# A change to a kernel

A Trainium2 kernel in Tile for eight cores. Each change is traced through the code before it is run; then its result is given, and at the end why.

## The inputs

From the reference program:

~~~python
kernel_name = 'mk_adaln_d1_jaxref_r8_e18a4b'
~~~

The reference program's inputs, by name, type and shape, before any split over the cores:

~~~text
L0_attn_x: bfloat16 [2, 1024, 256]
L0_attn_Wq: bfloat16 [256, 256]
L0_attn_Wk: bfloat16 [256, 256]
L0_attn_Wv: bfloat16 [256, 256]
L0_attn_Wg1: bfloat16 [256, 16]
L0_attn_Wg2: bfloat16 [16, 256]
L0_attn_bg2: bfloat16 [256]
L0_attn_Wgate: bfloat16 [256, 256]
L0_attn_norm_w: bfloat16 [16]
L0_attn_Wo: bfloat16 [256, 256]
L0_ffn_gate_w: bfloat16 [8, 256]
L0_ffn_expert_fc1: bfloat16 [8, 176, 256]
L0_ffn_expert_fc2: bfloat16 [8, 176, 256]
L0_ffn_expert_proj: bfloat16 [8, 256, 176]
L0_ffn_shared_fc1: bfloat16 [704, 256]
L0_ffn_shared_fc2: bfloat16 [704, 256]
L0_ffn_shared_proj: bfloat16 [256, 704]
L0_ffn_shared_gate_w: bfloat16 [1, 256]
L0_c: bfloat16 [2, 256]
L0_wmod: bfloat16 [256, 1536]
~~~

## The kernel

This version passes the check below.

~~~python
import numpy as np
from concourse import bass, mybir
AF = mybir.ActivationFunctionType
ALU = mybir.AluOpType
AX = mybir.AxisListType
BF = mybir.dt.bfloat16
F32 = mybir.dt.float32
GROUPS = [list(range(8))]
EPS = 1e-5
C_ID = 0
C_U = 128
C_X0 = 256
C_X1 = 264
C_SU = 272
C_S1 = 400
C_BK = 528
C_RP = 656
C_CM = 784
C_ME = 848
C_N = 850
def _tables():
    p = np.arange(128)
    c = np.zeros((128, C_N), np.float32)
    c[:, C_ID:C_ID + 128] = np.eye(128)
    sc = -1.0 / 16.0
    for j in range(128):
        c[:, C_U + j] = sc * ((p // 64 == j // 64) & (p % 64 > 0) & (p <= j))
        c[:, C_SU + j] = sc * (p > j)
        c[:, C_S1 + j] = sc
        c[:, C_BK + j] = (p // 16 == j // 16) / 16.0
        c[:, C_RP + j] = p == j % 16
    for t, base in ((0, C_X0), (1, C_X1)):
        g = t * 128 + p
        for k in range(4):
            hi = 64 * (k + 1)
            c[:, base + k] = sc * ((g > 64 * k) & ((g <= hi) if k < 3 else (g < 256)))
            c[:, base + 4 + k] = sc * (g <= 64 * k)
    for l in range(64):
        c[:, C_CM + l] = (p % 64) <= l
    c[:, C_ME] = 0.25 * ((p // 16) % 2 == 0)
    c[:, C_ME + 1] = 0.25 * ((p // 16) % 2 == 1)
    return c
def input_shard_spec():
    e = ("core_a", "core_b", "hbm")
    return {
        "L0_attn_x": ("core_a", ("core_b", "hbm"), None),
        "L0_c": ("core_a", None),
        "L0_ffn_expert_fc1": (e, None, None),
        "L0_ffn_expert_fc2": (e, None, None),
        "L0_ffn_expert_proj": (e, None, None),
    }
def kernel(tc, ins, outs):
    import ml_dtypes
    nc = tc.nc
    out = outs[0]
    ctab = _tables()
    ctab_d = nc.inline_tensor(ctab.astype(ml_dtypes.bfloat16), name="ctab")
    V, S, T, G = nc.vector, nc.scalar, nc.tensor, nc.gpsimd
    ET = mybir.EngineType
    with tc.sbuf_pool(name="sb", bufs=1) as sb, tc.psum_pool(name="ps", bufs=6) as pp, \
            tc.psum_pool(name="pso", bufs=1) as po, tc.sbuf_pool(name="wk", bufs=4) as wk, \
            tc.tile_pool(name="dram", bufs=1, space=bass.MemoryType.DRAM) as dp, \
            tc.manual_schedule(engines={ET.PE, ET.Activation, ET.DVE, ET.Pool, ET.SP}):
        def ps(shape, name, dt=F32):
            return pp.tile(shape, dt, name=name, tag="ps")
        def sbt(shape, name, dt=BF):
            return sb.tile(shape, dt, name=name)
        mine = [sbt([128, 768], f"mine{i}") for i in range(2)]
        W = [sbt([128, 8, 768], f"W{i}") for i in range(2)]
        st = sbt([128, 66], "st", F32)
        ST = sbt([128, 8, 66], "ST", F32)
        yt = [sbt([128, 256], "y0"), sbt([128, 128], "y1a"), sbt([128, 128], "y1b")]
        YT = [sbt([128, 8, 256], f"Y{t}") for t in range(2)]
        with tc.collective(replica_groups=GROUPS, shared_outs=[W[0][:], W[1][:], ST[:], YT[0][:], YT[1][:]], sems=6) as cc:
            D = nc.sync
            ct = sbt([128, C_N], "ct")
            xd = ins["L0_attn_x"][0]
            x = sbt([128, 2, 256], "x")
            D.dma_start(out=x[:], in_=xd.rearrange("(t p) c -> p t c", p=128))
            cT = sbt([128, 2], "cT")
            S.dma_start(out=cT[:], in_=ins["L0_c"][0].rearrange("(p k) -> p k", k=2))
            wm = sbt([128, 2, 1536], "wm")
            wmd = ins["L0_wmod"].rearrange("(p k) n -> p k n", k=2)
            def wload(key, name, eng=D):
                t = sbt([128, 2, 256], name)
                eng.dma_start(out=t[:], in_=ins[key].rearrange("(k p) n -> p k n", p=128))
                return t
            D.dma_start(out=wm[:, :, 0:512], in_=wmd[:, :, 0:512])
            D.dma_start(out=ct[:, 0:272], in_=ctab_d[:, 0:272])
            wg1 = sbt([128, 2, 16], "wg1")
            S.dma_start(out=wg1[:], in_=ins["L0_attn_Wg1"].rearrange("(k p) n -> p k n", p=128))
            S.preload_act_table_set("natural_log_exp_and_others")
            wg2 = sbt([16, 256], "wg2")
            D.dma_start(out=wg2[:], in_=ins["L0_attn_Wg2"][:, :])
            bg2 = sbt([1, 256], "bg2")
            D.dma_start(out=bg2[:], in_=ins["L0_attn_bg2"][:].unsqueeze(0))
            wk_ = wload("L0_attn_Wk", "wk_")
            wv = wload("L0_attn_Wv", "wv")
            wq = wload("L0_attn_Wq", "wq")
            D.dma_start(out=ct[:, 272:C_N], in_=ctab_d[:, 272:C_N])
            D.dma_start(out=wm[:, :, 512:768], in_=wmd[:, :, 512:768])
            fA = sbt([128, 2, 256], "fA")
            fB = sbt([128, 2, 256], "fB")
            pAB = sbt([128, 2, 256], "pAB")
            e1, e2 = ins["L0_ffn_expert_fc1"][0], ins["L0_ffn_expert_fc2"][0]
            D.dma_start(out=pAB[:, :, 0:176], in_=ins["L0_ffn_expert_proj"][0].rearrange("(k p) f -> p k f", p=128))
            D.dma_start(out=fA[:, 0, :], in_=e1[0:128, :])
            D.dma_start(out=fA[:, 1, :], in_=e2[0:128, :])
            wgate = wload("L0_attn_Wgate", "wgate")
            D.dma_start(out=fB[0:48, 0, :], in_=e1[128:176, :])
            D.dma_start(out=fB[0:48, 1, :], in_=e2[128:176, :])
            wo = wload("L0_attn_Wo", "wo")
            D.dma_start(out=wm[:, :, 768:1536], in_=wmd[:, :, 768:1536])
            xr = sbt([128, 2, 256], "xr")
            for t in range(2):
                D.dma_start(out=xr[64 * t:64 * t + 64], in_=xd[128 * t:128 * t + 128].rearrange("(u l) c -> l u c", u=2))
            vt = sbt([128, 2, 256], "vt")
            Vd = sbt([128, 2, 256], "Vd")
            V2 = sbt([128, 4, 2, 640], "V2")
            Tq = sbt([128, 4, 66], "Tq", F32)
            G.memset(V2[:, 2:4], 0.0)
            G.memset(Tq[:, 0], 0.0)
            Sr = sbt([128, 7, 2, 32], "Sr")
            G.memset(Sr[:, 6], 0.0)
            pid = G.partition_id()
            G.dma_start(out=fB[48:128, 0, :], in_=ins["L0_ffn_shared_fc1"][bass.ds(pid * 80, 80), :])
            G.dma_start(out=fB[48:128, 1, :], in_=ins["L0_ffn_shared_fc2"][bass.ds(pid * 80, 80), :])
            G.dma_start(out=pAB[:, :, 176:256], in_=ins["L0_ffn_shared_proj"][:, bass.ds(pid * 80, 80)].rearrange("(k p) f -> p k f", p=128))
            fH = sbt([64, 2, 256], "fH")
            G.dma_start(out=fH[:, 0, :], in_=ins["L0_ffn_shared_fc1"][640:704, :])
            G.dma_start(out=fH[:, 1, :], in_=ins["L0_ffn_shared_fc2"][640:704, :])
            pH = sbt([128, 2, 64], "pH")
            G.dma_start(out=pH[:], in_=ins["L0_ffn_shared_proj"][:, 640:704].rearrange("(k p) f -> p k f", p=128))
            nw = sbt([16, 1], "nw")
            G.dma_start(out=nw[:], in_=ins["L0_attn_norm_w"][:].unsqueeze(1))
            gw = sbt([9, 256], "gw")
            G.dma_start(out=gw[0:8, :], in_=ins["L0_ffn_gate_w"][:, :])
            G.dma_start(out=gw[8:9, :], in_=ins["L0_ffn_shared_gate_w"][:, :])
            idn = ct[:, C_ID:C_ID + 128]
            dm = sbt([128, 512], "dm")
            V.memset(dm[:], 0.0)
            eps = sbt([128, 1], "eps", F32)
            V.memset(eps[:], EPS)
            mhalf = sbt([128, 1], "mhalf", F32)
            V.memset(mhalf[:], -0.5)
            c40 = sbt([128, 1], "c40", F32)
            V.memset(c40[:], 40.0)
            nrow = sbt([1, 128], "nrow")
            V.memset(nrow[:], -1.0)
            onf = sbt([128, 128], "onf", F32)
            V.memset(onf[:], 1.0 / 256.0)
            V.memset(V2[:, 0:2], 0.0)
            gbase = G.snap((pid // 4) * 4)
            gquart = G.snap(pid % 4)
            PD = po.tile([128, 512], F32, name="PD", tag="O0")
            def dummy(n, N=512, to=None):
                to = ps([128, 512], "PE") if to is None else to
                for _ in range(n):
                    T.matmul(to[:, 0:N], dm[:, 0:128], dm[:, 0:N], start=True, stop=True)
            dummy(6, to=PD)
            dummy(2, to=PD)
            bs = sbt([128, 2, 6], "bs", F32)
            mv = sbt([128, 2, 2], "mv", F32)
            ce = sbt([128, 2], "ce", F32)
            S.activation(ce[:], cT[:], AF.Exp, scale=-1.0)
            for t in range(2):
                V.bn_stats(out=bs[:, t, :], in_=x[:, t, :])
            for t in range(2):
                V.bn_aggr(out=mv[:, t, :], in_=bs[:, t, :])
            ln1 = sbt([128, 2], "ln1", F32)
            rs1 = sbt([128, 2], "rs1", F32)
            S.activation(ln1[:], mv[:, :, 1], AF.Ln, bias=eps[:])
            S.activation(rs1[:], ln1[:], AF.Exp, scale=-0.5)
            wgp = ps([16, 2, 128], "wgp", BF)
            for k in range(2):
                T.transpose(wgp[:, k, :], wg1[:, k, :], idn)
            wg1T = sbt([16, 2, 128], "wg1T")
            S.activation(wg1T[:], wgp[:], AF.Copy, scale=-1.0)
            V.tensor_scalar(out=ce[:], in0=ce[:], scalar1=1.0, scalar2=None, op0=ALU.add)
            V.reciprocal(out=ce[:], in_=ce[:])
            sT = sbt([128, 2], "sT")
            V.tensor_tensor(out=sT[:], in0=ce[:], in1=cT[:], op=ALU.mult)
            xn = sbt([128, 2, 256], "xn")
            for t in range(2):
                V.tensor_scalar(out=xn[:, t, :], in0=x[:, t, :], scalar1=mv[:, t, 0:1], scalar2=rs1[:, t:t + 1], op0=ALU.subtract, op1=ALU.mult)
            me = sbt([128, 2], "me", F32)
            G.tensor_copy(out=me[:], in_=ct[:, C_ME:C_ME + 2])
            sTb = sbt([128, 2, 128], "sTb")
            G.tensor_copy(out=sTb[:], in_=sT[:].unsqueeze(2).to_broadcast([128, 2, 128]))
            def modcol(b0, name):
                m = ps([128, 4], "pm")
                for j in range(4):
                    for k in range(2):
                        T.matmul(m[:, j:j + 1], wm[:, k, b0 + 128 * j:b0 + 128 * j + 128], sT[:, k:k + 1], start=(k == 0), stop=(k == 1))
                o = sbt([128, 4], name, F32)
                V.tensor_copy(out=o[:, 0:2], in_=m[:, 0:2])
                V.tensor_scalar(out=o[:, 2:4], in0=m[:, 2:4], scalar1=1.0, scalar2=None, op0=ALU.add)
                return o
            m1 = modcol(0, "m1")
            xT = ps([128, 2, 256], "xT", BF)
            for t in range(2):
                for k in range(2):
                    T.transpose(xT[:, k, t * 128:t * 128 + 128], xn[:, t, k * 128:k * 128 + 128], idn)
            wgf = ps([128, 2, 256], "wgf")
            for k in range(2):
                T.matmul(wgf[:, k, :], wg1T[:, k, :], wg2[:], start=True, stop=True)
            Wg = sbt([128, 2, 256], "Wg")
            for k in range(2):
                S.copy(out=Wg[:, k, :], in_=wgf[:, k, :])
            nz = [ps([128, 256], f"nz{t}") for t in range(2)]
            for t in range(2):
                T.matmul(nz[t][:], nrow[:], bg2[:], start=True, stop=False)
            hT = sbt([128, 2, 256], "hT")
            for k in range(2):
                V.tensor_scalar(out=hT[:, k, :], in0=xT[:, k, :], scalar1=m1[:, 2 + k:3 + k], scalar2=m1[:, k:k + 1], op0=ALU.mult, op1=ALU.add)
            for t in range(2):
                for k in range(2):
                    T.matmul(nz[t][:], hT[:, k, t * 128:t * 128 + 128], Wg[:, k, :], start=False, stop=(k == 1))
            xq = po.tile([128, 2, 256], BF, name="xq", tag="O1")
            for t in range(2):
                for k in range(2):
                    T.transpose(xq[:, k].rearrange("p (u t l) -> p t u l", u=2, t=2)[:, t], x[:, t, k * 128:k * 128 + 128], idn)
            xTr = sbt([128, 2, 256], "xTr")
            uu = sbt([128, 2, 256], "uu", F32)
            sp = sbt([128, 2, 256], "sp")
            for t in range(2):
                V.tensor_scalar(out=uu[:, t, :], in0=nz[t][:], scalar1=40.0, scalar2=None, op0=ALU.min)
            V.tensor_copy(out=xTr[:], in_=xq[:])
            for t in range(2):
                S.activation(uu[:, t, :], uu[:, t, :], AF.Exp)
            for t in range(2):
                S.activation(uu[:, t, :], uu[:, t, :], AF.Ln, bias=1.0)
            ga_s = sbt([128, 2, 256], "ga_s", F32)
            ga_a = sbt([128, 2, 256], "ga_a", F32)
            gax = sbt([128, 2, 256], "gax", F32)
            def ga_mm(i):
                gm = ps([128, 256], f"gm{i}")
                b0 = (512, 1280)[i]
                for k in range(2):
                    T.matmul(gm[:], sTb[:, k, :], wm[:, k, b0:b0 + 256], start=(k == 0), stop=(k == 1))
                return gm
            def ga_abs(i, gm):
                S.activation(ga_a[:, i, :], gm[:], AF.Abs, scale=2.0)
            def ga_mul(i, gm):
                V.tensor_scalar(out=ga_s[:, i, :], in0=gm[:], scalar1=0.0, scalar2=0.5, op0=ALU.is_ge, op1=ALU.subtract)
                V.scalar_tensor_tensor(out=gax[:, i, :], in0=ga_a[:, i, :], scalar=0.5, in1=ga_s[:, i, :], op0=ALU.max, op1=ALU.mult)
            kt = ps([128, 2, 256], "kt")
            for t in range(2):
                for k in range(2):
                    T.matmul(kt[:, t, :], hT[:, k, t * 128:t * 128 + 128], wk_[:, k, :], start=(k == 0), stop=(k == 1))
            vp = ps([128, 2, 256], "vp")
            for t in range(2):
                for k in range(2):
                    T.matmul(vp[:, t, :], hT[:, k, t * 128:t * 128 + 128], wv[:, k, :], start=(k == 0), stop=(k == 1))
            kT = po.tile([128, 2, 256], F32, name="kT", tag="O0")
            for m in range(2):
                for k in range(2):
                    T.matmul(kT[:, m, :], wk_[:, k, m * 128:m * 128 + 128], hT[:, k, :], start=(k == 0), stop=(k == 1))
            gm0 = ga_mm(0)
            tA = ps([128, 768], "tA", BF)
            for i in range(2):
                for k in range(2):
                    T.transpose(tA[:, (2 * i + k) * 128:(2 * i + k) * 128 + 128], fA[:, i, k * 128:k * 128 + 128], idn)
            for k in range(2):
                T.transpose(tA[:, 512 + 128 * k:640 + 128 * k], pAB[:, k, 0:128], idn)
            for t in range(2):
                V.tensor_tensor(out=sp[:, t, :], in0=uu[:, t, :], in1=nz[t][:], op=ALU.max)
            S.copy(out=vt[:], in_=vp[:])
            for e in range(2):
                D.dma_start(out=Vd[64 * e:64 * e + 64], in_=vt[64 - 64 * e:128 - 64 * e])
            ga_abs(0, gm0)
            V.tensor_scalar(out=ga_s[:, 0, :], in0=gm0[:], scalar1=0.0, scalar2=0.5, op0=ALU.is_ge, op1=ALU.subtract)
            V.tensor_copy(out=mine[0][:], in_=tA[:])
            def v2(src, x):
                for e in range(2):
                    P = slice(64 * e, 64 * e + 64)
                    for t in range(2):
                        G.tensor_copy(out=V2[P, 2 * t + (e ^ x)].rearrange("p k (r q) -> p k r q", q=160)[:, :, :, 16 * e:16 * e + 16],
                                      in_=src[P, t].rearrange("p (k r e v) -> p k r e v", k=2, e=2, v=16)[:, :, :, e, :])
            v2(vt, 0)
            G.tensor_scalar(out=ga_a[:, 0, :], in0=ga_a[:, 0, :], scalar1=0.5, scalar2=None, op0=ALU.max)
            G.tensor_tensor(out=gax[:, 0, :], in0=ga_a[:, 0, :], in1=ga_s[:, 0, :], op=ALU.mult)
            H = ps([128, 2, 256], "H")
            T.matmul(H[:, 0, :], ct[:, C_SU:C_SU + 128], sp[:, 0, :], start=True, stop=False)
            T.matmul(H[:, 0, :], ct[:, C_S1:C_S1 + 128], sp[:, 1, :], start=False, stop=True)
            T.matmul(H[:, 1, :], ct[:, C_SU:C_SU + 128], sp[:, 1, :], start=True, stop=True)
            gt = [ps([128, 264], f"gt{k}") for k in range(2)]
            Mp = ps([128, 68], "Mp")
            def gt_mm(k):
                for t in range(2):
                    T.matmul(gt[k][:, t * 128:t * 128 + 128], sp[:, t, k * 128:k * 128 + 128], ct[:, C_U:C_U + 128], start=True, stop=True)
                for t in range(2):
                    cx = C_X0 if t == 0 else C_X1
                    T.matmul(gt[k][:, 256:264], sp[:, t, k * 128:k * 128 + 128], ct[:, cx:cx + 8], start=(t == 0), stop=(t == 1))
            gt_mm(0)
            gt_mm(1)
            for k in range(2):
                for t in range(2):
                    T.matmul(Mp[:, 64 + k:65 + k], sp[:, t, k * 128:k * 128 + 128], ct[:, C_S1:C_S1 + 1], start=(t == 0), stop=(t == 1))
            T.matmul(Mp[:, 66:67], ct[0:16, C_RP:C_RP + 128], nw[:], start=True, stop=True)
            qT = po.tile([128, 2, 256], F32, name="qT", tag="O1")
            for m in range(2):
                for k in range(2):
                    T.matmul(qT[:, m, :], wq[:, k, m * 128:m * 128 + 128], hT[:, k, :], start=(k == 0), stop=(k == 1))
            eH = sbt([128, 2, 256], "eH", F32)
            Ke = sbt([128, 2, 256], "Ke")
            for t in range(2):
                S.activation(eH[:, t, :], H[:, t, :], AF.Exp)
            for t in range(2):
                V.tensor_tensor(out=Ke[:, t, :], in0=kt[:, t, :], in1=eH[:, t, :], op=ALU.mult)
            eN = sbt([128, 2, 256], "eN", F32)
            eG = sbt([128, 2, 264], "eG", F32)
            nwf = sbt([128, 1], "nwf", F32)
            Kh = sbt([128, 2, 256], "Kh")
            Kz = sbt([128, 2, 4, 2, 64], "Kz")
            Qh = sbt([128, 2, 256], "Qh")
            for k in range(2):
                S.activation(eN[:, k, :], gt[k][:, 0:256], AF.Exp, scale=-1.0)
            S.activation(st[:, 64:66], Mp[:, 64:66], AF.Exp)
            V.tensor_copy(out=nwf[:], in_=Mp[:, 66:67])
            for k in range(2):
                for t in range(2):
                    for r in range(4):
                        c0 = k * 128 + 32 * r
                        T.matmul(Mp[32 * r:32 * r + 32, 32 * k:32 * k + 32], Ke[:, t, c0:c0 + 32], vt[:, t, c0:c0 + 32], start=(t == 0), stop=(t == 1))
            tB = ps([128, 768], "tB", BF)
            for i in range(2):
                for k in range(2):
                    T.transpose(tB[:, (2 * i + k) * 128:(2 * i + k) * 128 + 128], fB[:, i, k * 128:k * 128 + 128], idn)
            for k in range(2):
                T.transpose(tB[:, 512 + 128 * k:640 + 128 * k], pAB[:, k, 128:256], idn)
            for k in range(2):
                S.activation(eG[:, k, :], gt[k][:], AF.Exp)
            S.copy(out=mine[1][:], in_=tB[:])
            for k in range(2):
                V.tensor_tensor(out=Kh[:, k, :], in0=kT[:, k, :], in1=eN[:, k, :], op=ALU.mult)
            V.tensor_tensor(out=st[:, 0:64].rearrange("p (k e v) -> p k e v", k=2, e=2), in0=Mp[:, 0:64].rearrange("p (k e v) -> p k e v", k=2, e=2),
                            in1=me[:].unsqueeze(1).unsqueeze(3).to_broadcast([128, 2, 2, 16]), op=ALU.mult)
            for e in range(2):
                V.tensor_scalar(out=Kz[:, :, :, e, :], in0=Kh[:].rearrange("p k (c l) -> p k c l", c=4), scalar1=me[:, e:e + 1], scalar2=None, op0=ALU.mult)
            for k in range(2):
                V.tensor_tensor(out=Qh[:, k, :], in0=qT[:, k, :], in1=eG[:, k, 0:256], op=ALU.mult)
            fc = sbt([128, 6, 2, 2], "fc", F32)
            meb = me[:].unsqueeze(1).unsqueeze(1)
            for n0, c in ((0, 0), (3, 1), (5, 2)):
                G.tensor_tensor(out=fc[:, n0:n0 + 1], in0=eG[:, :, 256 + c:257 + c].rearrange("p k c -> p c k").unsqueeze(3).to_broadcast([128, 1, 2, 2]),
                                in1=meb.to_broadcast([128, 1, 2, 2]), op=ALU.mult)
            incS = cc.remote_dma_broadcast_einops(ST[:], st[:], remote_sem=cc.sems[1], repeat="R p f -> S p R f")
            incA = cc.remote_dma_broadcast_einops(W[0][:], mine[0][:], remote_sem=cc.sems[0], repeat="R p f -> S p R f")
            for n, p, c in ((1, 0, 1), (4, 3, 2), (2, 1, 2)):
                G.tensor_tensor(out=fc[:, n:n + 1], in0=fc[:, p:p + 1], in1=eG[:, :, 256 + c:257 + c].rearrange("p k c -> p c k").unsqueeze(3).to_broadcast([128, 1, 2, 2]), op=ALU.mult)
            incB = cc.remote_dma_broadcast_einops(W[1][:], mine[1][:], remote_sem=cc.sems[2], repeat="R p f -> S p R f")
            v2(Vd, 1)
            kp = ps([128, 2, 256], "kp", BF)
            KV1 = ps([128, 192], "KV1")
            m2p = KV1[:, 128:160]
            for j in range(4):
                for k in range(2):
                    T.matmul(m2p[:, j:j + 1], wm[:, k, 768 + 128 * j:896 + 128 * j], sT[:, k:k + 1], start=(k == 0), stop=(k == 1))
            for k in range(2):
                if k == 1:
                    for m in range(2):
                        T.matmul(m2p[:, 4 + 9 * m:13 + 9 * m], gw[:, m * 128:m * 128 + 128], idn[0:9, 0:9], start=True, stop=True)
                for t in range(2):
                    T.transpose(kp[:, t, k * 128:k * 128 + 128], Kh[:, k, t * 128:t * 128 + 128], idn)
            Kt = sbt([128, 2, 256], "Kt")
            S.copy(out=Kt[:], in_=kp[:])
            gp = ps([128, 2, 256], "gp")
            for m in range(2):
                for k in range(2):
                    T.matmul(gp[:, m, :], wgate[:, k, m * 128:m * 128 + 128], hT[:, k, :], start=(k == 0), stop=(k == 1))
            PQ = ps([128, 512], "PE")
            dummy(1, to=PQ)
            gl = sbt([128, 2, 256], "gl")
            ge = sbt([128, 2, 256], "ge", F32)
            gb_ = sbt([128, 2, 256], "gb_")
            S.activation(ge[:], gp[:], AF.Relu, bias=c40[:])
            S.activation(gl[:], gp[:], AF.Copy, scale=nwf[:])
            KV = [po.tile([128, 2, 2, 32], F32, name="KV0", tag="O0"), KV1[:, 0:128].rearrange("p (t k f) -> p t k f", t=2, k=2)]
            for t in range(2):
                for k in range(2):
                    for cp in range(2):
                        if t + cp == 2:
                            continue
                        P = slice(64 * cp, 64 * cp + 64)
                        for r in range(4):
                            c0 = k * 128 + 32 * r
                            T.matmul(KV[cp][32 * r:32 * r + 32, t, k, :], Kt[P, t, c0:c0 + 32], vt[P, t, c0:c0 + 32], start=True, stop=True)
            dummy(1, to=PQ)
            AT = [ps([128, 4, 2, 64], f"AT{r}") for r in range(4)]
            for k in range(2):
                for c in range(4):
                    for r in range(4):
                        T.matmul(AT[r][:, c, k, :], Kz[32 * r:32 * r + 32, k, c].rearrange("p e l -> p (e l)"),
                                 Qh[32 * r:32 * r + 32, k, 64 * c:64 * c + 64], start=True, stop=True)
            gwm = sbt([128, 2, 9], "gwm", F32)
            m2 = sbt([128, 4], "m2", F32)
            V.tensor_copy(out=m2[:, 0:2], in_=m2p[:, 0:2])
            V.tensor_scalar(out=m2[:, 2:4], in0=m2p[:, 2:4], scalar1=1.0, scalar2=None, op0=ALU.add)
            gwT = sbt([128, 2, 9], "gwT", F32)
            V.tensor_copy(out=gwT[:].rearrange("p k n -> p (k n)"), in_=m2p[:, 4:22])
            V.tensor_tensor(out=gwm[:], in0=gwT[:], in1=m2[:, 2:4].unsqueeze(2).to_broadcast([128, 2, 9]), op=ALU.mult)
            for j in range(3):
                kv = KV[j % 2][:, j // 2].rearrange("p k (e v) -> p (k e) v", v=16)
                n0, m = (0, 3, 5)[j], 3 - j
                V.tensor_tensor(out=Sr[:, n0:n0 + m].rearrange("p c k (e v) -> p c (k e) v", v=16), in0=kv.unsqueeze(1).to_broadcast([128, m, 4, 16]),
                                in1=fc[:, n0:n0 + m].rearrange("p c k e -> p c (k e)").unsqueeze(3).to_broadcast([128, m, 4, 16]), op=ALU.mult)
            def split(dst, src):
                V.tensor_copy(out=dst[:, 0], in_=src)
                V.tensor_tensor(out=dst[:, 1], in0=src, in1=dst[:, 0], op=ALU.subtract)
            gwc = sbt([128, 2, 9], "gwc", F32)
            wgs = sbt([128, 2, 2, 9], "wgs")
            gws = sbt([128, 2, 2, 9], "gws")
            gm1 = ga_mm(1)
            gc = KV1[:, 160:176]
            for k in range(2):
                T.matmul(gc[:, 0:9], onf[:], gwm[:, k, :], start=(k == 0), stop=(k == 1))
            cm = ct[:, C_CM:C_CM + 64]
            Am = sbt([128, 4, 8, 64], "Am")
            Ae = sbt([128, 2, 8, 64], "Ae")
            cmb = cm.unsqueeze(1).to_broadcast([128, 8, 64])
            for r in (2, 3):
                S.copy(out=Ae[:, r - 2], in_=AT[r][:].rearrange("p c k l -> p (c k) l"))
            for r in (0, 1):
                V.tensor_tensor(out=Am[:, r], in0=AT[r][:].rearrange("p c k l -> p (c k) l"), in1=cmb, op=ALU.mult)
            for r in (2, 3):
                V.tensor_tensor(out=Am[:, r], in0=Ae[:, r - 2], in1=cmb, op=ALU.mult)
            V.tensor_tensor(out=gwc[:], in0=gwm[:], in1=gc[:, 0:9].unsqueeze(1).to_broadcast([128, 2, 9]), op=ALU.subtract)
            split(gws, gwc[:])
            wog = sbt([128, 2, 256], "wog")
            V.tensor_tensor(out=wog[:], in0=wo[:], in1=gax[:, 0:1, :].to_broadcast([128, 2, 256]), op=ALU.mult)
            S.activation(ge[:], ge[:], AF.Exp, scale=-1.0, bias=c40[:])
            S.activation(ge[:], ge[:], AF.Ln, bias=1.0)
            S.activation(gb_[:], ge[:], AF.Exp, scale=-1.0)
            gbr = sbt([128, 256], "gbr", F32)
            ga_abs(1, gm1)
            cc.wait_inc(cc.sems[1], incS, acquire=[ST[:]])
            G.tensor_copy(out=Tq[:, 1:4, :], in_=ST[:, bass.ds(gbase, 3), :])
            tq = sbt([128, 64], "tq", F32)
            for j in (2, 3):
                G.tensor_tensor(out=tq[:].rearrange("p (k f) -> p k f", k=2), in0=Tq[:, j - 1, 0:64].rearrange("p (k f) -> p k f", k=2),
                                in1=Tq[:, j, 64:66].unsqueeze(2).to_broadcast([128, 2, 32]), op=ALU.mult)
                G.tensor_tensor(out=Tq[:, j, 0:64], in0=Tq[:, j, 0:64], in1=tq[:], op=ALU.add)
            S0c = sbt([128, 4, 2, 32], "S0c")
            G.tensor_tensor(out=S0c[:], in0=Tq[:, bass.ds(gquart, 1), 0:64].rearrange("p o (k f) -> p o k f", k=2).to_broadcast([128, 4, 2, 32]),
                            in1=eG[:, :, 260:264].rearrange("p k c -> p c k").unsqueeze(3).to_broadcast([128, 4, 2, 32]), op=ALU.mult)
            O = [po.tile([128, 2, 128], F32, name=f"O{t}", tag=f"O{t}") for t in range(2)]
            def av(r):
                for c in range(4):
                    for k in range(2):
                        T.matmul(O[c % 2][:, k, 64 * (c // 2):64 * (c // 2) + 64], V2[:, c, k, 128 * r:128 * r + 128],
                                 Am[:, r, c * 2 + k, :], start=False, stop=(r == 3 and c >= 2 and k == 1))
            def st_mm(L, c, start=False):
                t, cp = c // 2, c % 2
                for k in range(2):
                    for r in range(4):
                        R = slice(32 * r, 32 * r + 32)
                        T.matmul(O[cp][R, k, 64 * t:64 * t + 64], L[R, k, :], Qh[R, k, 64 * c:64 * c + 64], start=(start and k == 0), stop=False)
            for n, c in ((6, 0), (0, 1), (1, 2), (2, 3), (3, 2), (4, 3), (5, 3)):
                st_mm(Sr[:, n], c, start=(n in (6, 0)))
            av(0)
            av(1)
            for c in range(4):
                st_mm(S0c[:, c], c)
            av(2)
            av(3)
            gs = sbt([128, 2, 256], "gs")
            V.tensor_tensor(out=gs[:], in0=gl[:], in1=gb_[:], op=ALU.mult)
            wgT = ps([128, 2, 256], "wgT", BF)
            for k in range(2):
                for m in range(2):
                    T.transpose(wgT[:, m, k * 128:k * 128 + 128], wog[:, k, m * 128:m * 128 + 128], idn)
            wogT = sbt([128, 2, 256], "wogT")
            V.tensor_copy(out=wogT[:], in_=wgT[:])
            sq = sbt([128, 2, 2, 128], "sq")
            rr = sbt([128, 2, 2, 128], "rr", F32)
            rb = sbt([128, 2, 2, 128], "rb")
            og0 = sbt([128, 2, 2, 128], "og0")
            og = sbt([128, 2, 2, 128], "og")
            x1 = sbt([128, 2, 256], "x1", F32)
            xb = sbt([128, 2, 256], "xb")
            h2 = sbt([128, 2, 256], "h2")
            mv2 = sbt([128, 2, 2], "mv2", F32)
            rs2 = sbt([128, 2], "rs2", F32)
            krow = sbt([128, 9], "krow", F32)
            for t in range(2):
                S.activation(sq[:, t], O[t][:], AF.Square)
            S.copy(out=gbr[:], in_=gm1[:])
            def og0_mul(t):
                V.tensor_tensor(out=og0[:, t].rearrange("p k (u l) -> p k u l", u=2), in0=O[t][:].rearrange("p k (u l) -> p k u l", u=2),
                                in1=gs[:].rearrange("p k (u c l) -> p c k u l", u=2, c=2)[:, t], op=ALU.mult)
            ssl = []
            for t in range(2):
                og0_mul(t)
                ss = ps([128, 2, 128], "ss")
                ssl.append(ss)
                for k in range(2):
                    T.matmul(ss[:, k, :], ct[:, C_BK:C_BK + 128], sq[:, t, k, :], start=True, stop=True)
            for t in range(2):
                S.activation(rr[:, t], ssl[t][:], AF.Ln, bias=eps[:])
            for t in range(2):
                S.activation(rb[:, t], rr[:, t], AF.Exp, scale=-0.5)
            WG = ps([128, 2, 16], "WG")
            for m in range(2):
                n = 0
                for k in range(2):
                    for h in range(2):
                        T.matmul(WG[:, m, 0:9], wogT[:, k, m * 128:m * 128 + 128], gws[:, h, k, :], start=(n == 0), stop=(n == 3))
                        n += 1
            kr = ps([128, 16], "kr")
            for k in range(2):
                T.matmul(kr[:, 0:9], m2[:, k:k + 1].to_broadcast([128, 128]), gwT[:, k, :], start=(k == 0), stop=(k == 1))
            G.tensor_scalar(out=ga_s[:, 1, :], in0=gbr[:], scalar1=0.0, scalar2=0.5, op0=ALU.is_ge, op1=ALU.subtract)
            G.tensor_scalar(out=ga_a[:, 1, :], in0=ga_a[:, 1, :], scalar1=0.5, scalar2=None, op0=ALU.max)
            G.tensor_tensor(out=gax[:, 1, :], in0=ga_a[:, 1, :], in1=ga_s[:, 1, :], op=ALU.mult)
            wH = sbt([128, 256], "wH")
            wHr = sbt([64, 256], "wHr")
            wHp = sbt([64, 256], "wHp")
            tHH = ps([128, 2, 256], "tHH", BF)
            tH = tHH[:, 0, :].rearrange("p (a f) -> p a f", f=64)
            for i in range(2):
                for k in range(2):
                    T.transpose(tH[:, 2 * i + k, :], fH[:, i, k * 128:k * 128 + 128], idn[0:64, 0:64])
            for k in range(2):
                T.transpose(tHH[0:64, 1, 128 * k:128 * k + 128], pH[:, k, :], idn)
            S.copy(out=wH[:], in_=tHH[:, 0, :])
            S.copy(out=wHr[:], in_=tHH[0:64, 1, :])
            Atl = []
            b2 = sbt([128, 2, 6], "b2", F32)
            lgl = []
            def lg_mm(t):
                lg = ps([128, 16], "lg")
                lgl.append(lg)
                n = 0
                for k in range(2):
                    for h in range(2):
                        T.matmul(lg[:, 0:9], og[:, t, k, :], wgs[:, h, k, :], start=(n == 0), stop=False)
                        T.matmul(lg[:, 0:9], xTr[:, k, t * 128:t * 128 + 128], gws[:, h, k, :], start=False, stop=(n == 3))
                        n += 1
            def x1_add(t):
                V.tensor_tensor(out=x1[:, t, :], in0=Atl[t][:], in1=xr[:, t, :], op=ALU.add)
            def x1_var(t):
                V.bn_aggr(out=mv2[:, t, :], in_=b2[:, t, :])
                if t == 0:
                    S.activation(rs2[:, 0:1], mv2[:, 0, 1:2], AF.Ln, bias=eps[:])
                    S.activation(rs2[:, 0:1], rs2[:, 0:1], AF.Exp, scale=-0.5)
                    S.preload_act_table_set("silu_and_others")
                else:
                    G.tensor_scalar(out=rs2[:, 1:2], in0=mv2[:, 1, 1:2], scalar1=EPS, scalar2=None, op0=ALU.add)
                    G.tensor_tensor(out=rs2[:, 1:2], in0=rs2[:, 1:2], in1=mhalf[:], op=ALU.pow)
            def post3(t):
                V.tensor_scalar(out=xb[:, t, :], in0=x1[:, t, :], scalar1=mv2[:, t, 0:1], scalar2=rs2[:, t:t + 1], op0=ALU.subtract, op1=ALU.mult)
            for t in range(2):
                V.tensor_tensor(out=og[:, t], in0=og0[:, t], in1=rb[:, t], op=ALU.mult)
                At = ps([128, 256], "At")
                Atl.append(At)
                for k in range(2):
                    T.matmul(At[:], og[:, t, k, :], wog[:, k, :], start=(k == 0), stop=(k == 1))
                if t == 0:
                    V.tensor_copy(out=wgs[:, 0], in_=WG[:, :, 0:9])
                else:
                    V.tensor_tensor(out=wgs[:, 1], in0=WG[:, :, 0:9], in1=wgs[:, 0], op=ALU.subtract)
            lg_mm(0)
            lg_mm(1)
            x1_add(0)
            V.tensor_copy(out=krow[:], in_=kr[:, 0:9])
            V.bn_stats(out=b2[:, 0, :], in_=x1[:, 0, :])
            x1_var(0)
            x1_add(1)
            V.bn_stats(out=b2[:, 1, :], in_=x1[:, 1, :])
            post3(0)
            x1_var(1)
            dummy(3)
            G.tensor_tensor(out=wHp[:], in0=wHr[:], in1=gax[0:64, 1, :], op=ALU.mult)
            cc.wait_inc(cc.sems[0], incA, acquire=[W[0][:]])
            for r0 in (0, 4):
                G.tensor_tensor(out=W[0][:, r0:r0 + 4, 512:768], in0=W[0][:, r0:r0 + 4, 512:768],
                                in1=gax[:, 1:2, :].to_broadcast([128, 4, 256]), op=ALU.mult)
            cc.wait_inc(cc.sems[2], incB, acquire=[W[1][:]])
            for r0 in (0, 4):
                G.tensor_tensor(out=W[1][:, r0:r0 + 4, 512:768], in0=W[1][:, r0:r0 + 4, 512:768],
                                in1=gax[:, 1:2, :].to_broadcast([128, 4, 256]), op=ALU.mult)
            def post4a(t):
                hp = []
                for k in range(2):
                    hp.append(po.tile([128, 128], BF, name=f"hp{t}{k}", tag=f"O{k}"))
                    T.transpose(hp[k][:], xb[:, t, k * 128:k * 128 + 128], idn)
                return hp
            def post4b(t, hp):
                for k in range(2):
                    o = h2[:, k, t * 128:t * 128 + 128]
                    if t == 0:
                        V.tensor_scalar(out=o, in0=hp[k][:], scalar1=m2[:, 2 + k:3 + k], scalar2=m2[:, k:k + 1], op0=ALU.mult, op1=ALU.add)
                    else:
                        S.activation(o, hp[k][:], AF.Identity, scale=m2[:, 2 + k:3 + k], bias=m2[:, k:k + 1])
            combT = sbt([9, 2, 128], "combT")
            def w2(n, name, dt=F32):
                return sbt([128, 2, n], name, dt)
            l9, m8, dd, th, den, ex, sm, mk = (w2(n, nm) for n, nm in ((9, "l9"), (8, "m8"), (9, "dd"), (9, "th"), (8, "den"), (8, "ex"), (1, "sm"), (8, "mk")))
            cb = w2(9, "cb", BF)
            def router_a():
                for t in range(2):
                    if t == 1:
                        post4b(0, hp0)
                    V.scalar_tensor_tensor(out=l9[:, t], in0=lgl[t][:, 0:9], scalar=rs2[:, t:t + 1], in1=krow[:], op0=ALU.mult, op1=ALU.add)
                for t in range(2):
                    V.max(out=m8[:, t, :], in_=l9[:, t, 0:8])
                V.tensor_tensor(out=dd[:, :, 0:8], in0=l9[:, :, 0:8], in1=m8[:, :, 0:1].to_broadcast([128, 2, 8]), op=ALU.subtract)
                V.tensor_copy(out=dd[:, :, 8:9], in_=l9[:, :, 8:9])
                S.activation(th[:], dd[:], AF.Tanh, scale=0.5)
                V.tensor_tensor(out=mk[:], in0=l9[:, :, 0:8], in1=m8[:, :, 1:2].to_broadcast([128, 2, 8]), op=ALU.is_ge)
            def router_b():
                V.tensor_scalar(out=den[:], in0=th[:, :, 0:8], scalar1=-1.0, scalar2=1.0, op0=ALU.mult, op1=ALU.add)
                V.tensor_scalar(out=cb[:, :, 8:9], in0=th[:, :, 8:9], scalar1=0.5, scalar2=0.5, op0=ALU.mult, op1=ALU.add)
                V.reciprocal(out=den[:], in_=den[:])
                V.scalar_tensor_tensor(out=ex[:], in0=th[:, :, 0:8], scalar=1.0, in1=den[:], op0=ALU.add, op1=ALU.mult)
                V.tensor_tensor(out=mk[:], in0=mk[:], in1=ex[:], op=ALU.mult)
                V.tensor_reduce(out=sm[:], in_=ex[:], op=ALU.add, axis=AX.X)
                u_mul(0, 0, u0)
                V.reciprocal(out=sm[:], in_=sm[:])
                V.tensor_tensor(out=cb[:, :, 0:8], in0=mk[:], in1=sm[:].to_broadcast([128, 2, 8]), op=ALU.mult)
            def router_c():
                ctp = po.tile([9, 2, 128], BF, name="ctp", tag="O0")
                for t in range(2):
                    T.transpose(ctp[:, t, :], cb[:, t, :], idn)
                V.tensor_copy(out=combT[:], in_=ctp[:])
            MO = {}
            GR = [(0, 0), (0, 4), (1, 0), (1, 4)]
            def up(t, g, us, mid=None):
                w, r0 = GR[g]
                hh = [ps([128, 4, 128], f"h{i}") for i in range(2)]
                for i in range(2):
                    if i == 1 and mid is not None:
                        mid()
                    for j in range(4):
                        for k in range(2):
                            T.matmul(hh[i][:, j, :], W[w][:, r0 + j, (2 * i + k) * 128:(2 * i + k) * 128 + 128], h2[:, k, t * 128:t * 128 + 128],
                                     start=(k == 0), stop=(k == 1))
                s = wk.tile([128, 4, 128], BF, name="s", tag="s")
                S.activation(s[:], hh[0][:], AF.Silu)
                us.append((s, hh[1]))
            def u_mul(t, g, us):
                s, h = us[g]
                u = sbt([128, 4, 128], f"u{t}{g}")
                V.tensor_tensor(out=u[:], in0=s[:], in1=h[:], op=ALU.mult)
                us[g] = u
            def uph(t, us):
                h1 = ps([64, 2, 128], "h1h")
                for i in range(2):
                    for k in range(2):
                        T.matmul(h1[:, i, :], wH[:, (2 * i + k) * 64:(2 * i + k) * 64 + 64], h2[:, k, t * 128:t * 128 + 128], start=(k == 0), stop=(k == 1))
                s = wk.tile([64, 128], BF, name="sh", tag="sh")
                S.activation(s[:], h1[:, 0, :], AF.Silu)
                us.append((s, h1))
            def uh_mul(t, us):
                s, h1 = us[4]
                u = sbt([64, 128], f"uh{t}")
                V.tensor_tensor(out=u[:], in0=s[:], in1=h1[:, 1, :], op=ALU.mult)
                us[4] = u
            CB = [[sbt([128, 8, 128], f"CB{t}{w}") for w in range(2)] for t in range(2)]
            CBH = sbt([64, 2, 128], "CBH")
            cbd = dp.tile([2, 9, 128], BF, name="cbd")
            def comb_load():
                D.dma_start(out=cbd[:, :, :].rearrange("t e l -> e t l"), in_=combT[:])
                for t in range(2):
                    D.dma_start(out=CB[t][0][:], in_=cbd[t, 0:8, :].unsqueeze(0).to_broadcast([128, 8, 128]))
                    D.dma_start(out=CB[t][1][0:48], in_=cbd[t, 0:8, :].unsqueeze(0).to_broadcast([48, 8, 128]))
                    D.dma_start(out=CB[t][1][48:128], in_=cbd[t, 8:9, :].unsqueeze(0).to_broadcast([80, 8, 128]))
                    D.dma_start(out=CBH[:, t, :], in_=cbd[t, 8:9, :].to_broadcast([64, 128]))
            def comb(t, g, us, E=V):
                w, r0 = GR[g]
                E.tensor_tensor(out=us[g][:], in0=us[g][:], in1=CB[t][w][:, r0:r0 + 4, :], op=ALU.mult)
            def combh(t, us):
                V.tensor_tensor(out=us[4][:], in0=us[4][:], in1=CBH[:, t, :], op=ALU.mult)
            def down(m, t, g, us, first=False, last=False, cols=slice(0, 256)):
                if first:
                    MO[m] = po.tile([128, cols.stop - cols.start], F32, name=f"MO{m}", tag=f"O{(0, 1, 0)[m]}")
                d = slice(512 + cols.start, 512 + cols.stop)
                if g == 4:
                    T.matmul(MO[m][:], us[4][:], wHp[:, cols], start=first, stop=last)
                    return
                w, r0 = GR[g]
                for j in range(4):
                    T.matmul(MO[m][:], us[g][:, j, :], W[w][:, r0 + j, d], start=(first and j == 0), stop=(last and j == 3))
            od = out.rearrange("b t c -> (b t) c").rearrange("(r t u l) c -> t u l r c", t=2, u=2, l=64)
            def store(u, t, eng):
                eng.dma_start(out=od[t, u], in_=YT[u][64 * t:64 * t + 64])
            incY = [0, 0]
            def fin(i, t, cols):
                y = yt[i]
                V.tensor_tensor(out=y[:], in0=MO[i][:], in1=x1[:, t, cols], op=ALU.add)
                incY[t] += 0
                iy = cc.remote_dma_broadcast_einops(YT[t][:, :, cols], y[:], remote_sem=cc.sems[3 + i], repeat="R p f -> S p R f")
                return iy
            u0, u1 = [], []
            hp0 = post4a(0)
            router_a()
            post3(1)
            up(0, 0, u0)
            up(0, 1, u0)
            hp1 = post4a(1)
            post4b(1, hp1)
            router_b()
            up(0, 2, u0, mid=router_c)
            comb_load()
            u_mul(0, 1, u0)
            up(0, 3, u0)
            u_mul(0, 2, u0)
            uph(0, u0)
            u_mul(0, 3, u0)
            uh_mul(0, u0)
            up(1, 0, u1)
            u_mul(1, 0, u1)
            up(1, 1, u1)
            comb(0, 0, u0)
            u_mul(1, 1, u1)
            up(1, 2, u1)
            comb(0, 1, u0)
            u_mul(1, 2, u1)
            up(1, 3, u1)
            uph(1, u1)
            comb(0, 2, u0)
            comb(0, 3, u0)
            combh(0, u0)
            comb(1, 0, u1, G)
            comb(1, 1, u1, G)
            down(0, 0, 0, u0, first=True)
            down(0, 0, 1, u0)
            u_mul(1, 3, u1)
            uh_mul(1, u1)
            down(0, 0, 2, u0)
            down(0, 0, 3, u0)
            down(0, 0, 4, u0, last=True)
            comb(1, 2, u1)
            i0 = fin(0, 0, slice(0, 256))
            comb(1, 3, u1)
            combh(1, u1)
            ii = []
            AB = ((1, slice(0, 128)), (2, slice(128, 256)))
            for m, cols in AB:
                for g in range(3):
                    down(m, 1, g, u1, first=(g == 0), cols=cols)
            for m, cols in AB:
                for g in range(3, 5):
                    down(m, 1, g, u1, last=(g == 4), cols=cols)
                ii.append(fin(m, 1, cols))
            cc.wait_inc(cc.sems[3], i0, acquire=[YT[0][:]])
            store(0, 0, nc.sync)
            store(0, 1, G)
            for i in range(2):
                cc.wait_inc(cc.sems[4 + i], ii[i], acquire=[YT[1][:]])
            store(1, 0, nc.sync)
            store(1, 1, S)
~~~

## The check

Each version is built for the chip and then run in the instruction-level simulator with its race detector on. The run must end, and the outputs must be finite and agree with the reference within bounds. A version can fail by a data race, a semaphore race, a deadlock, NaN or inf, wrong values, a read of memory that it has not written, or a refusal by the build. The simulator fills memory that was never written with NaN and refuses most reads of bytes that still belong to an earlier tile. Tile gives a tile its slot at its first write; tiles of one tag take their slots in the order in which the code first writes them, while other ready work may be reordered; a deadlock over slots is found when the kernel is built.

## Change 1, to the kernel above

~~~diff
--- before.py
+++ after.py
@@ -1,5 +1,7 @@
 import numpy as np
 from concourse import bass, mybir
+from concourse.kernels.custom_comms.operand import get_peer_info
+from concourse.libnrt import PhysicalAddress, logical_to_physical_core_id
 AF = mybir.ActivationFunctionType
 ALU = mybir.AluOpType
 AX = mybir.AxisListType
@@ -49,6 +51,10 @@
         "L0_ffn_expert_fc2": (e, None, None),
         "L0_ffn_expert_proj": (e, None, None),
     }
+def _to_root(logical, node):
+    def address(k):
+        return PhysicalAddress.from_phys(logical_to_physical_core_id(k, node), node_id=node)
+    return get_peer_info(address(logical), address(logical - logical % 8))
 def kernel(tc, ins, outs):
     import ml_dtypes
     nc = tc.nc
@@ -131,11 +137,6 @@
             G.dma_start(out=fH[:, 1, :], in_=ins["L0_ffn_shared_fc2"][640:704, :])
             pH = sbt([128, 2, 64], "pH")
             G.dma_start(out=pH[:], in_=ins["L0_ffn_shared_proj"][:, 640:704].rearrange("(k p) f -> p k f", p=128))
-            nw = sbt([16, 1], "nw")
-            G.dma_start(out=nw[:], in_=ins["L0_attn_norm_w"][:].unsqueeze(1))
-            gw = sbt([9, 256], "gw")
-            G.dma_start(out=gw[0:8, :], in_=ins["L0_ffn_gate_w"][:, :])
-            G.dma_start(out=gw[8:9, :], in_=ins["L0_ffn_shared_gate_w"][:, :])
             idn = ct[:, C_ID:C_ID + 128]
             dm = sbt([128, 512], "dm")
             V.memset(dm[:], 0.0)
@@ -183,10 +184,15 @@
             xn = sbt([128, 2, 256], "xn")
             for t in range(2):
                 V.tensor_scalar(out=xn[:, t, :], in0=x[:, t, :], scalar1=mv[:, t, 0:1], scalar2=rs1[:, t:t + 1], op0=ALU.subtract, op1=ALU.mult)
+            sTb = sbt([128, 2, 128], "sTb")
+            G.tensor_copy(out=sTb[:], in_=sT[:].unsqueeze(2).to_broadcast([128, 2, 128]))
             me = sbt([128, 2], "me", F32)
             G.tensor_copy(out=me[:], in_=ct[:, C_ME:C_ME + 2])
-            sTb = sbt([128, 2, 128], "sTb")
-            G.tensor_copy(out=sTb[:], in_=sT[:].unsqueeze(2).to_broadcast([128, 2, 128]))
+            nw = sbt([16, 1], "nw")
+            G.dma_start(out=nw[:], in_=ins["L0_attn_norm_w"][:].unsqueeze(1))
+            gw = sbt([9, 256], "gw")
+            G.dma_start(out=gw[0:8, :], in_=ins["L0_ffn_gate_w"][:, :])
+            G.dma_start(out=gw[8:9, :], in_=ins["L0_ffn_shared_gate_w"][:, :])
             def modcol(b0, name):
                 m = ps([128, 4], "pm")
                 for j in range(4):
@@ -685,13 +691,9 @@
             od = out.rearrange("b t c -> (b t) c").rearrange("(r t u l) c -> t u l r c", t=2, u=2, l=64)
             def store(u, t, eng):
                 eng.dma_start(out=od[t, u], in_=YT[u][64 * t:64 * t + 64])
-            incY = [0, 0]
             def fin(i, t, cols):
                 y = yt[i]
                 V.tensor_tensor(out=y[:], in0=MO[i][:], in1=x1[:, t, cols], op=ALU.add)
-                incY[t] += 0
-                iy = cc.remote_dma_broadcast_einops(YT[t][:, :, cols], y[:], remote_sem=cc.sems[3 + i], repeat="R p f -> S p R f")
-                return iy
             u0, u1 = [], []
             hp0 = post4a(0)
             router_a()
@@ -732,10 +734,9 @@
             down(0, 0, 3, u0)
             down(0, 0, 4, u0, last=True)
             comb(1, 2, u1)
-            i0 = fin(0, 0, slice(0, 256))
+            fin(0, 0, slice(0, 256))
             comb(1, 3, u1)
             combh(1, u1)
-            ii = []
             AB = ((1, slice(0, 128)), (2, slice(128, 256)))
             for m, cols in AB:
                 for g in range(3):
@@ -743,11 +744,19 @@
             for m, cols in AB:
                 for g in range(3, 5):
                     down(m, 1, g, u1, last=(g == 4), cols=cols)
-                ii.append(fin(m, 1, cols))
-            cc.wait_inc(cc.sems[3], i0, acquire=[YT[0][:]])
+                fin(m, 1, cols)
+            parts = ((0, slice(0, 256)), (1, slice(0, 128)), (1, slice(128, 256)))
+            for arm in tc.SwitchCoreId([ET.Pool], n=256):
+                rank, base = arm.logical % 8, arm.logical - arm.logical % 8
+                to = _to_root(arm.logical, arm.node_id_4)
+                for i, (t, cols) in enumerate(parts):
+                    cc.remote_dma(YT[t][:, rank, cols], yt[i][:], remote_sem=cc.sems[3 + i], pid=to.peer_pid, routing_id=to.peer_routing_id,
+                                  dma_engine_mask=to.peer_dma_mask)
+                if rank == 0:
+                    inc = sum(bin(_to_root(base + r, arm.node_id_4).peer_dma_mask).count("1") for r in range(8))
+                    for i, (t, cols) in enumerate(parts):
+                        cc.wait_inc(cc.sems[3 + i], inc, acquire=[YT[t][:]])
             store(0, 0, nc.sync)
-            store(0, 1, G)
-            for i in range(2):
-                cc.wait_inc(cc.sems[4 + i], ii[i], acquire=[YT[1][:]])
+            store(0, 1, S)
             store(1, 0, nc.sync)
             store(1, 1, S)
~~~

### Trace

1. Hunks in order.
- Imports: `get_peer_info`, `PhysicalAddress`, `logical_to_physical_core_id`.
- New helper `_to_root(logical, node)`, giving peer information from a core to core `logical - logical % 8`.
- The loads of `nw` and `gw` on the Pool queue move from before the memsets of `dm` to after the `sTb` and `me` copies. `sTb` and `me` swap places.
- `fin` keeps its add into `yt[i]` and loses the broadcast into `YT[t][:, :, cols]` on `cc.sems[3 + i]`. `incY` goes too.
- `i0` and `ii` disappear.
- A `tc.SwitchCoreId([ET.Pool], n=256)` block sends each `yt[i]` to one core. Only the arm with `rank == 0` waits on sems 3, 4 and 5.
- The three old waits go, and `store(0, 1, ...)` moves from Pool to ScalarE.

2. Do the moved loads still precede their readers? `nw` is read by `T.matmul(Mp[:, 66:67], ct[0:16, C_RP:C_RP + 128], nw[:], ...)`, and `gw` by the `m2p[:, 4 + 9 * m:13 + 9 * m]` matmuls. Both stand far below the new place. The names and shapes are the same: `[16, 1]`, and `[9, 256]` filled by rows 0:8 and 8:9. Tile draws the dependency from each DMA write to the matmul.

3. Can the move create a cycle on Pool? The loads now queue behind `G.tensor_copy(out=sTb[:], in_=sT[:]...)`. `sT` comes from `ce` and `cT` on VectorE, and `ce` from ScalarE's Exp of `cT`. None of those needs `nw` or `gw`. `me` reads `ct[:, C_ME:C_ME + 2]`, columns 848 and 849, loaded by the Sync DMA of `272:C_N`, which does not need Pool. The chain ends without returning to Pool.

4. Does the swap of `me` and `sTb` matter? The two copies write different tiles and read different tiles. `sTb` is first used by `ga_mm(0)` and `me` by the `st` product, both later. That closes on the operands alone.

5. Are the sends legal in shape? Part 0 is t=0, cols 0:256: `YT[0][:, rank, 0:256]` is `[128, 256]` and `yt[0]` is `[128, 256]`. Part 1 is `YT[1][:, rank, 0:128]` against `yt[1]`, `[128, 128]`. Part 2 is `YT[1][:, rank, 128:256]` against `yt[2]`, `[128, 128]`. The shapes match. For rank 0 the slot is 0, for rank 3 slot 3, for rank 7 slot 7, so the eight senders fill disjoint slots of the destination. All are bf16.

6. Who writes `yt` before the send? `fin(0, ...)`, `fin(1, ...)` and `fin(2, ...)` add on VectorE into `yt[0]`, `yt[1]` and `yt[2]`, and the switch follows all three. The sends read those tiles, so the dependency is on tracked accesses.

7. Does the count at the root balance? At the root `inc` is the sum of set bits of the masks for r = 0 to 7, computed by the same `_to_root(base + r, ...)` that each sender uses for `dma_engine_mask`. With masks of b0 to b7 bits, sems 3, 4 and 5 should each rise by b0 + ... + b7, if a remote DMA adds one per engine in its mask. The Trainium skill says a DMA's participating engines each post a +1 as their data lands; whether `remote_dma` posts exactly one per masked engine is in lines not printed. Each part has its own semaphore, and the wait is for the whole total, so a later part cannot fill an earlier count.

8. Is the root's read ordered? In arm rank 0 the wait names `acquire=[YT[t][:]]` for t = 0, then t = 1 twice. Stores stand after the switch on Sync and ScalarE, and read `YT[0]` and `YT[1]`. The acquire is an access of those tiles within the switch, so Tile makes the stores follow it. At the root all eight slots have landed by then.

9. What do the other seven ranks store? Take logical 3: rank 3, base 0. Its arm issues `cc.remote_dma(YT[t][:, 3, cols], yt[i][:], ..., pid=to.peer_pid, ...)`, whose destination core is core 0. `if rank == 0:` is false, so no wait and no acquire. After the switch the common lines run: `store(0, 0, nc.sync)`, `store(0, 1, S)`, `store(1, 0, nc.sync)`, `store(1, 1, S)`, each being `eng.dma_start(out=od[t, u], in_=YT[u][64 * t:64 * t + 64])`. These read every slot of core 3's own `YT[0]` and `YT[1]`.

10. Who writes core 3's `YT`? The search for writers: the tiles are made by `sbt([128, 8, 256], f"Y{t}")`, named in `shared_outs`, formerly filled by the eight peers' `remote_dma_broadcast_einops`. That line is removed. No memset covers them; the memsets write `V2`, `Tq`, `Sr`, `dm`, `eps`, `mhalf`, `c40`, `nrow` and `onf`. No sender aims at core 3, because `address(logical - logical % 8)` is always core 0 of the group. A middle rank 5 and the last rank 7 go the same way. So on ranks 1 to 7 not one byte of `YT` is ever written, and four DMAs read all of it.

11. Could those stores be harmless? The passing version made each core store the complete result in its own `out`, and no line restricts the stores to the root. The memory is filled with NaN, so the seven cores would copy NaN into `out` if the simulator let the read through. Whether the comparison reads every core's `out` or only the root's is decided in lines not printed. The read of unwritten memory takes place on those cores either way, on every schedule.

12. The remaining places. `store(0, 1, S)` sits behind ScalarE's last Silu and before `store(1, 1, S)`; both are HWDGE DMAs with plain copies and the same dtype, which is legal there. The Trainium skill says DMAs of several queues share engines without order, and the four stores write disjoint `od[t, u]` regions, so none is needed. The non-root arm has no wait at its end, yet `yt` is not rewritten later. The 256 arms cost code on Pool only.

13. Weighing. The root path is consistent as printed: disjoint slots, matching totals and an acquire before the stores. Uncertain points are the unseen meaning of the mask and of the self-send. The fault is on ranks 1 to 7, certain on every schedule: the stores read `YT` that nothing writes after the broadcast is gone. The forecast is a read of never-written memory, which would otherwise show as NaN in those cores' outputs. A pass remains possible if only the root's output is judged and unwritten DMA sources are tolerated.

Verdict before the run: it reads memory that it has not written, or goes out of bounds (chance of passing: 36 in 100).

### Result

The version read memory that it had not written, or went out of bounds.

~~~text
concourse.bass_interp.WorkerFailure: Worker process crashed during simulation: 2 (exit code 1), 3 (exit code 1), 4 (exit code 1), 5 (exit code 1), 6 (exit code 1), 7 (exit code 1), 8 (exit code 1)
Worker 2 raised RuntimeError: Attempt to read data for sbuf tensor Y0_119 (id: 15) accessed memory that's uninitialized
(The other workers' errors are in this exception's `raised`, and on stderr.)
~~~

## Trying a fix

Steps 9 to 11 found it: workers 2 to 8 crash, Worker 2 on `Y0_119`, which is `YT[0]` on a core that `_to_root` never targets. The repair keeps the four stores to the core whose slots are filled, so they go in the `rank == 0` arm, on Pool, the switch's only engine.

~~~diff
--- before.py
+++ after.py
@@ -757,6 +757,5 @@
                     for i, (t, cols) in enumerate(parts):
                         cc.wait_inc(cc.sems[3 + i], inc, acquire=[YT[t][:]])
-            store(0, 0, nc.sync)
-            store(0, 1, S)
-            store(1, 0, nc.sync)
-            store(1, 1, S)
+                    for u in range(2):
+                        for t in range(2):
+                            store(u, t, G)
~~~

Ranks 1 to 7 no longer read `YT`, and the root's stores wait for that arm's counts, so the unwritten read is gone. Pool already issued a store of this shape in the passing version. The main risk is the check itself: if it compares every core's `out`, seven outputs are now unwritten. The mask's bit count against the remote increments is a smaller risk, as is a DMA inside 256 arms. Chance of passing: 50 in 100.

The patched version passed the check.

The run confirms that no core now reads an unwritten `YT`; on a chip the patched version was not run. The patch cures the fault by leaving the stores to the root. It gives up the Sync and ScalarE queues, as all four stores are now on Pool. "A DMA inside 256 arms" is too wide for the stores: only the 32 arms with `rank == 0` hold them. The moved `nw` and `gw` loads were not tested alone.

## Why change 1 failed

The check's rule decides: SBUF that was never written may as a rule not be read as the source of a `dma_start`. Before the change the broadcast in `fin` filled all eight slots on every core, and that protected the common stores.

No wait could have replaced it, since nothing is sent to `YT` on ranks 1 to 7. The waits in the `rank == 0` arm do not hold those cores either: `cc.wait_inc` only declares a count, and the join pads the arms that announced less, so on ranks 1 to 7 a dependent after the switch is released with no bytes landed. On a chip the same DMAs would copy whatever bytes SBUF held into those cores' `out`.

The trace in hindsight. The forecast was right. Steps 9 and 10 decided it, and both hold. Step 7 rested on left-out lines for how `remote_dma` counts, and step 11 on lines that choose which outputs are judged. The patched version keeps the same sends and counts, so its pass bears out the totals for that run. Its cores of ranks 1 to 7 write no `out` at all, which makes it likely that only the root's output is compared. The "certain on every schedule" of step 13 stands, as no schedule adds a writer. No second fault was named, and none showed.

To carry over. When a broadcast to all cores becomes a send to one root, look for every common line after the switch that still reads the receive buffer, and find who writes it on the cores that are not the root. A padded count at the join releases such a read without any data.
